# A change to a kernel

A Trainium2 kernel in raw Bass. Each change is traced through the code before it is run; then its result is given, and at the end why.

## The inputs

From the reference program:

~~~python
kernel_name = 'mk_gnn_resnorm_d4_gnn_r8_17ee26'
~~~

The reference program's inputs, by name, type and shape:

~~~text
x: float32 [6250, 64]
src: int32 [200000]
dst: int32 [200000]
edge_attr_32: float32 [200000, 32]
edge_attr_4: float32 [200000, 4]
edge_type_33: int32 [200000]
edge_type_64: int32 [200000]
L0_gnn_w1: float32 [32, 32]
L0_gnn_b1: float32 [32]
L0_gnn_w2: float32 [32, 1024]
L0_gnn_b2: float32 [1024]
L1_gnn_weight: float32 [8, 64, 64]
L1_gnn_w_comp: float32 [64, 8]
L1_gnn_loop_weight: float32 [64, 64]
L1_gnn_bias: float32 [64]
L2_gnn_weight: float32 [64, 64]
L2_gnn_bias: float32 [64]
L3_gnn_relation_emb: float32 [32, 64]
~~~

## The kernel

This version passes the check below. Parts that the changes do not touch are left out, as marked.

~~~python
from contextlib import ExitStack
import concourse.bass as bass
from concourse import mybir
ALU = mybir.AluOpType
ACT = mybir.ActivationFunctionType
F32 = mybir.dt.float32
I32 = mybir.dt.int32
U32 = mybir.dt.uint32
BF16 = mybir.dt.bfloat16
AX = mybir.AxisListType.X
P = 128
N, D, E = 6250, 64, 200000
NC = (N + P - 1) // P
NPAD = NC * P
LAST = N - (NC - 1) * P
EP = 125
ET = E // EP
GS = 2 * P
BG = 8
BT = 2 * BG
NG = -(-(E + NC * (GS - 1)) // GS)
NB = -(-NG // BG)
NB += NB % 2
NG = NB * BG
NT = NG * 2
SLOTS = NG * GS
MUL, HID, SH, NBAS, NREL1 = 16, 32, 4, 8, 64
NREL3 = 32
RA = 48
R_SH, R_SRC, R_LANE, R_COEF = 32, 36, 37, 40
RB = 4
# ... lines 32 to 36 left out
CBITS = (NC - 1).bit_length()
PACK = 24 // CBITS
SEED = 2
class Chain:
    def __init__(self, eng, sem):
        self.eng, self.sem, self.n = eng, sem, 0
    def step(self, ins):
        self.n += 1
        ins.then_inc(self.sem, 1)
    def sync(self):
        self.eng.wait_ge(self.sem, self.n)
    def do(self, ins):
        self.step(ins)
        self.sync()
    def restart(self):
        self.eng.sem_clear(self.sem)
        self.n = 0
def hold(eng, turn, sem, val):
    eng.wait_ge(sem, val)
    eng.sem_inc(turn, 1)
def alloc(nc, ctx):
    def sb(name, shape, dt=F32):
        return ctx.enter_context(nc.sbuf_tensor(name, shape, dt))
# ... lines 60 to 64 left out
def rank_phase(nc, g, x, src, dst, rec_a, rec_b):
    with ExitStack() as ctx:
        sb, ps, sem = alloc(nc, ctx)
# ... lines 68 to 73 left out
        acc = sb("acc", [EP, ET])
# ... lines 75 to 92 left out
        chain_s = sem("rank_chain")
# ... lines 94 to 101 left out
        def _(pool):
# ... lines 103 to 107 left out
            pool.memset(f[:, :, 0:R_LANE], 0.0).then_inc(fill_done, 1)
            pool.memset(f[:, :, R_LANE:R_LANE + 1], -1.0).then_inc(fill_done, 1)
            pool.memset(f[:, :, R_LANE + 1:RA], 0.0).then_inc(fill_done, 1)
# ... lines 111 to 114 left out
        def _(sp):
# ... lines 116 to 126 left out
            with sp.Fori(0, m_a) as m:
                sp.dma_start(ra[:, bass.ds(m, 1), :], fill[:, :]).then_inc(filled, 16)
            with sp.Fori(0, m_b) as m:
                sp.dma_start(rb[:, bass.ds(m, 1), :], fill_b[:, :]).then_inc(filled, 16)
# ... lines 131 to 193 left out
                ch.do(dve.scalar_tensor_tensor(out=g["map"][k][:, :], in0=four[:, :, 1], scalar=float(2 ** CBITS),
                                               in1=four[:, :, 0], op0=ALU.mult, op1=ALU.add))
# ... lines 196 to 203 left out
def scatter_phase(nc, g, ea_t, ea4, type64, type33, w1, b1, w_comp, rec_a, rec_b):
    with ExitStack() as ctx:
        sb, ps, sem = alloc(nc, ctx)
        C = 16
        NBLK = ET // C
        W = C * EP
# ... lines 210 to 219 left out
        rec = [sb(f"rec{q}", [EP, C, RA]) for q in range(2)]
# ... lines 221 to 232 left out
        chain_s = sem("s_chain")
        typed = sem("typed")
        hots = sem("hots")
# ... lines 236 to 238 left out
        turn = sem("s_turn")
        block = ctx.enter_context(nc.Block())
        @block.sync
        def _(sp):
# ... lines 243 to 246 left out
            with sp.Fori(0, NBLK // 2) as it:
                for q in range(2):
                    b = it * 2 + q
                    sp.wait_ge(edges_done, b + 1)
                    sp.dma_start(eat[q][0:HID, :], ea_t[:, bass.ds(b * W, W)]).then_inc(in_loaded[q], 16)
                    sp.dma_start(t64[q][:, :], type64[:, bass.ds(b * W, W)].broadcast_to([NREL1, W])).then_inc(in_loaded[q], 16)
                    sp.wait_ge(sent[q], it * (32 * C) + 16)
                    sp.dma_start(rec[q][:, :, R_SH:R_SH + SH], ea4[:, bass.ds(b * C, C), :]).then_inc(sh_loaded[q], 16)
        @block.gpsimd
        def _(pool):
            for q in range(2):
                pool.dma_start(scrap[:, q, :], b1).then_inc(sent[q], 16)
            with pool.Fori(0, NBLK // 2) as it:
                for q in range(2):
# ... lines 261 to 264 left out
                    for j in range(C):
                        pool.indirect_dma_start(rec_a[:, :], bass.IndirectOffsetOnAxis(ap=slot[q][:, 0, j:j + 1], axis=0),
                                                rec[q][:, j, :], None).then_inc(sent[q], 16)
# ... lines 268 to 272 left out
        def _(pe):
# ... lines 274 to 277 left out
            pe.sem_inc(edges_done, SEED)
            pe.sem_inc(deg_done, 1)
            with pe.Fori(0, NBLK // 2) as it:
                for q in range(2):
# ... lines 282 to 287 left out
                    for j in range(C):
                        ins = pe.matmul(p_coef[q][0:EP, j * NBAS:(j + 1) * NBAS], oht[q][:, j * EP:(j + 1) * EP], wcs[:, :],
                                        start=True, stop=True)
                    ins.then_inc(edges_done, 1)
                    hold(pe, turn, hots, b + 1)
                    for k in range(2):
                        for j in range(C):
                            ins = pe.matmul(p_deg[k][:, 0:NC], ohl[:, k, j, :], ohh[:, k, j, :], start=False,
                                            stop=False, skip_group_check=True)
                    ins.then_inc(deg_done, 1)
        @block.scalar
        def _(act):
            act.sem_inc(acted, 2 * SEED)
            with act.Fori(0, NBLK // 2) as it:
                for q in range(2):
# ... lines 303 to 305 left out
                    act.activation(rec[q][:, :, 0:HID], p_hid[q][0:EP, :, :], ACT.Silu).then_inc(acted, 1)
# ... lines 307 to 309 left out
        def _(dve):
# ... lines 311 to 322 left out
            lane3 = g["row"][0:EP, :].unsqueeze(1).broadcast_to([EP, C, P])
            chunk3 = g["row"][0:EP, 0:NC].unsqueeze(1).broadcast_to([EP, C, NC])
            with dve.Fori(0, NBLK // 2) as it:
                for q in range(2):
# ... lines 327 to 348 left out
                    dve.sem_inc(hots, 1)
# ... lines 350 to 365 left out
def bc(ap, shape):
    return ap.broadcast_to(shape)
# ... lines 368 to 372 left out
def norm_phase(nc, g, upd, scale, table, tag, bias=None, relu=False, extra=None):
    with ExitStack() as ctx:
        sb, ps, sem = alloc(nc, ctx)
# ... lines 376 to 379 left out
        chain_s, var_done, root_done, x_done = both
# ... lines 381 to 414 left out
def times_phase(nc, g, src, weight, width, dst, tag, w=None):
    with ExitStack() as ctx:
        sb, ps, sem = alloc(nc, ctx)
        K = 7
        stage = sb("stage" + tag, [P, K, D])
        turned = sb("turned" + tag, [D, 8, P])
# ... lines 421 to 425 left out
        staged, turn_done, copied, out_done, kept, turn = both
# ... lines 427 to 436 left out
        def _(dve):
            dve.sem_inc(kept, 1)
            with dve.Fori(0, NC // K) as i:
                hold(dve, turn, kept, i + 1)
                dve.tensor_copy(stage[:, :, :], src[:, bass.ds(i * K, K), 0:D]).then_inc(staged, 1)
                hold(dve, turn, out_done, i + 1)
                dve.tensor_copy(dst[:, bass.ds(i * K, K), 0:width],
                                p_out[:, 0:K * width].rearrange("p (k d) -> p k d", d=width)).then_inc(kept, 1)
        @block.tensor
        def _(pe):
            pe.wait_ge(loaded, 16)
            with pe.Fori(0, NC // K) as i:
                hold(pe, turn, staged, i + 1)
                for k in range(K):
                    ins = pe.transpose(p_turn[:, k, :], stage[:, k, :], g["ident"][:, :])
                ins.then_inc(turn_done, 1)
                hold(pe, turn, copied, i + 1)
                for k in range(K):
                    ins = pe.matmul(p_out[:, k * width:(k + 1) * width], turned[:, k, :], w[:, :], start=True, stop=True)
                ins.then_inc(out_done, 1)
        @block.scalar
        def _(act):
            with act.Fori(0, NC // K) as i:
                hold(act, turn, turn_done, i + 1)
                act.activation(turned[:, 0:K, :], p_turn[:, 0:K, :], ACT.Copy).then_inc(copied, 1)
# ... lines 462 to 480 stand in the diff
        sb, ps, sem = alloc(nc, ctx)
        COLS = 4 * MUL * MUL
        w2s = sb("w2s", [HID + 1, COLS])
        rec = [sb(f"l0_rec{q}", [P, BT, RA]) for q in range(2)]
        idx = [sb(f"l0_idx{q}", [P, BT], U32) for q in range(2)]
        hot = [sb(f"l0_hot{q}", [P, BT, P]) for q in range(2)]
        xg = [sb(f"l0_xg{q}", [P, BT, D]) for q in range(2)]
        feat = [sb(f"feat{q}", [P, BT, 6, MUL]) for q in range(2)]
        vec = sb("vec", [P, BT, 3 * MUL])
        hid_t = [sb(f"hid_t{q}", [HID + 1, 4, P]) for q in range(2)]
        prod = [sb(f"prod{k}", [P, 96, MUL]) for k in range(3)]
        red = sb("red", [P, BT, 96])
        msg = sb("msg", [P, BT, D])
        p_turn = ps("l0_turn", [HID, 4, P])
        p_rad = [ps(f"p_rad{q}", [P, COLS]) for q in range(2)]
# ... lines 496 to 504 stand in the diff
        def _(sp):
            sp.dma_start(w2s[0:HID, :], w2).then_inc(loaded, 16)
            sp.dma_start(w2s[HID:HID + 1, :], b2).then_inc(loaded, 16)
            with sp.Fori(0, NB // 2) as it:
                for q in range(2):
                    b = it * 2 + q
                    sp.wait_ge(rec_used, b + 1)
                    sp.dma_start(rec[q][:, :, :].rearrange("p (n k) r -> p n (k r)", k=2),
                                 ra[:, bass.ds(b * BG, BG), :]).then_inc(rec_in[q], 16)
        @block.gpsimd
        def _(pool):
            ch = Chain(pool, pc)
            with pool.Fori(0, NB // 2) as it:
                for q in range(2):
                    b = it * 2 + q
                    hold(pool, turn, rec_in[q], it * 16 + 16)
                    ch.step(pool.tensor_copy(idx[q][:, :], rec[q][:, :, R_SRC]))
                    ch.step(pool.tensor_copy(g["src_a"][:, bass.ds(b * BT, BT)], rec[q][:, :, R_SRC]))
                    ch.step(pool.tensor_copy(g["lane_a"][:, bass.ds(b * BT, BT)], rec[q][:, :, R_LANE]))
                    ch.sync()
# ... lines 525 to 530 stand in the diff
            act.sem_inc(kept, SEED)
            with act.Fori(0, NB) as b:
                for k in range(BT // 4):
                    hold(act, turn, turned, b * (BT // 4) + k + 1)
                    hold(act, turn, rad_done, b * BT + 4 * k + 1)
                    act.activation(hid_t[k % 2][0:HID, :, :], p_turn[:, :, :], ACT.Copy).then_inc(kept, 1)
        @block.tensor
        def _(pe):
            pe.wait_ge(w_done, 1)
            pe.sem_inc(rad_done, 5)
            Q = BT // 4
            def turn_quad(b, q, k):
                hold(pe, turn, kept, b * Q + (k + SEED))
                for j in range(4):
                    ins = pe.transpose(p_turn[:, j, :], rec[q][:, 4 * k + j, 0:HID], g["ident"][:, :])
                ins.then_inc(turned, 1)
            def tile(b, j):
                hold(pe, turn, tile_done, b * BT + (j + 1))
                for h in range(2):
                    ins = pe.matmul(p_rad[j % 2][:, h * 512:(h + 1) * 512], hid_t[j // 4 % 2][:, j % 4, :],
                                    w2s[:, h * 512:(h + 1) * 512], start=True, stop=True)
                ins.then_inc(rad_done, 1)
            def first_tiles(b, q, trip):
                hold(pe, turn, rec_in[q], trip * 16 + 16)
                turn_quad(b, q, 0)
                hold(pe, turn, kept, b * Q + (1 + SEED))
# ... lines 557 to 570 stand in the diff
                    ins = pe.matmul(p_sum[:, j // 2, :], hot[q][:, j, :], msg[:, j, :], start=(j % 2 == 0), stop=(j % 2 == 1))
                ins.then_inc(sum_done, 1)
            first_tiles(0, 0, 0)
            all_blocks(pe, NB, body)
        @block.vector
        def _(dve):
            ch = Chain(dve, chain_s)
            alpha = (2.0 * MUL) ** -0.5
            for q in range(2):
                ch.step(dve.memset(hid_t[q][HID:HID + 1, :, :], 1.0))
            ch.step(dve.memset(acc[:, :, :], 0.0))
            dve.wait_ge(loaded, 32)
            ch.step(dve.tensor_scalar(w2s[:, 0:MUL * MUL], w2s[:, 0:MUL * MUL], alpha, None, ALU.mult))
            ch.step(dve.tensor_scalar(w2s[:, MUL * MUL:COLS], w2s[:, MUL * MUL:COLS], alpha * 3.0 ** -0.5, None, ALU.mult))
            ch.sync()
            ch.restart()
            dve.sem_inc(w_done, 1)
# ... lines 588 to 631 stand in the diff
                                        bc(sh1.unsqueeze(2), [P, BT, MUL, 3]), ALU.mult))
# ... lines 633 to 644 stand in the diff
            ch.do(dve.reciprocal(g["inv_out"][:, :], g["inv_out"][:, :]))
def relation_phase(nc, g, table, rec_a, z):
    with ExitStack() as ctx:
# ... lines 648 to 654 stand in the diff
        coef_in = [sem(f"coef_in{q}") for q in range(2)]
        gathered = [sem(f"l1_gathered{q}") for q in range(2)]
        hot_done, outer_done, sum_done, block_done, turn, chain_s, pc, added = (
            sem("l1_" + n) for n in ("hot_done", "outer_done", "sum_done", "block_done", "turn", "chain", "pool_chain", "added"))
        block = ctx.enter_context(nc.Block())
        ra = rec_a.rearrange("(n p k) r -> p n k r", p=P, k=2)
        @block.sync
        def _(sp):
            with sp.Fori(0, NB // 2) as it:
                for q in range(2):
                    b = it * 2 + q
                    sp.wait_ge(block_done, b + 1)
                    for k in range(2):
                        sp.dma_start(coef[q][:, :, :].rearrange("p (n k) r -> p n k r", k=2)[:, :, k, :],
                                     ra[:, bass.ds(b * BG, BG), k, R_COEF:RA]).then_inc(coef_in[q], 16)
        @block.gpsimd
        def _(pool):
            ch = Chain(pool, pc)
            with pool.Fori(0, NB // 2) as it:
                for q in range(2):
                    b = it * 2 + q
                    hold(pool, turn, block_done, b + 1)
                    ch.do(pool.tensor_copy(idx[q][:, :], g["src_a"][:, bass.ds(b * BT, BT)]))
                    ch.restart()
                    for j in range(BT):
                        pool.indirect_dma_start(xg[q][:, j, :], None, table[:, :],
                                                bass.IndirectOffsetOnAxis(ap=idx[q][:, j:j + 1], axis=0)).then_inc(gathered[q], 16)
# ... lines 682 to 696 stand in the diff
            ch.do(dve.memset(z[:, :, :], 0.0))
            ch.restart()
# ... lines 699 to 730 stand in the diff
        K = NBAS * D // P
        w = sb("basis_w", [P, K, D])
        stage = sb("b_stage", [P, K, P])
        turned = sb("b_turned", [P, K, P])
        p_turn = ps("b_turn", [P, K, P])
        p_out = ps("b_out", [P, D])
        loaded, staged, turn_done, copied, out_done, kept, turn = (sem("b_" + n) for n in (
            "loaded", "staged", "turn_done", "copied", "out_done", "kept", "turn"))
# ... lines 739 to 744 left out
        def _(dve):
            dve.sem_inc(kept, 1)
            with dve.Fori(0, NC) as i:
                hold(dve, turn, kept, i + 1)
                dve.tensor_copy(stage[:, :, :].rearrange("p k d -> p (k d)").unsqueeze(1), z[:, bass.ds(i, 1), :]).then_inc(staged, 1)
                hold(dve, turn, out_done, i + 1)
                at = acc[:, bass.ds(i, 1), :]
                dve.tensor_tensor(at, at, p_out[:, :].unsqueeze(1), ALU.add).then_inc(kept, 1)
        @block.tensor
        def _(pe):
            pe.wait_ge(loaded, 16)
            with pe.Fori(0, NC) as i:
                hold(pe, turn, staged, i + 1)
                for k in range(K):
                    ins = pe.transpose(p_turn[:, k, :], stage[:, k, :], g["ident"][:, :])
                ins.then_inc(turn_done, 1)
                hold(pe, turn, copied, i + 1)
                for k in range(K):
                    ins = pe.matmul(p_out[:, :], turned[:, k, :], w[:, k, :], start=(k == 0), stop=(k == K - 1))
                ins.then_inc(out_done, 1)
        @block.scalar
        def _(act):
            with act.Fori(0, NC) as i:
                hold(act, turn, turn_done, i + 1)
                act.activation(turned[:, :, :], p_turn[:, :, :], ACT.Copy).then_inc(copied, 1)
def bias_phase(nc, g, bias, row, tag):
    with ExitStack() as ctx:
        _, _, sem = alloc(nc, ctx)
# ... lines 773 to 778 left out
def spread_phase(nc, g, table, acc):
    with ExitStack() as ctx:
        sb, ps, sem = alloc(nc, ctx)
        idx = [sb(f"l2_idx{q}", [P, BT], U32) for q in range(2)]
        hot = [sb(f"l2_hot{q}", [P, BT, P]) for q in range(2)]
        xg = [sb(f"l2_xg{q}", [P, BT, D]) for q in range(2)]
        p_sum = [ps(f"l2_sum{q}", [P, BG, D]) for q in range(2)]
        gathered = [sem(f"l2_gathered{q}") for q in range(2)]
        hot_done, sum_done, added, turn, chain_s, pc = (
            sem("l2_" + n) for n in ("hot_done", "sum_done", "added", "turn", "chain", "pool_chain"))
        block = ctx.enter_context(nc.Block())
        @block.gpsimd
        def _(pool):
            ch = Chain(pool, pc)
            with pool.Fori(0, NB // 2) as it:
                for q in range(2):
# ... lines 795 to 798 left out
                    for j in range(BT):
                        pool.indirect_dma_start(xg[q][:, j, :], None, table[:, :],
                                                bass.IndirectOffsetOnAxis(ap=idx[q][:, j:j + 1], axis=0)).then_inc(gathered[q], 16)
        @block.tensor
        def _(pe):
            pe.sem_inc(sum_done, SEED)
            with pe.Fori(0, NB // 2) as it:
                for q in range(2):
# ... lines 807 to 810 left out
                    for j in range(BT):
                        ins = pe.matmul(p_sum[q][:, j // 2, :], hot[q][:, j, :], xg[q][:, j, :], start=(j % 2 == 0),
                                        stop=(j % 2 == 1))
                    ins.then_inc(sum_done, 1)
        @block.vector
        def _(dve):
            ch = Chain(dve, chain_s)
            ch.do(dve.memset(acc[:, :, :], 0.0))
            ch.restart()
            dve.sem_inc(added, SEED)
            lane3 = bc(g["row"][:, :].unsqueeze(1), [P, BT, P])
            with dve.Fori(0, NB // 2) as it:
                for q in range(2):
                    b = it * 2 + q
                    dve.wait_ge(sum_done, b + 1)
# ... lines 826 to 833 stand in the diff
    with ExitStack() as ctx:
        _, _, sem = alloc(nc, ctx)
        chain_s, rooted, degreed, h_done, stored = (sem("sc_" + n) for n in ("chain", "rooted", "degreed", "h_done", "stored"))
        block = ctx.enter_context(nc.Block())
        @block.vector
        def _(dve):
            ch = Chain(dve, chain_s)
            ch.do(dve.tensor_scalar(g["stat"][:, :], g["deg"][1][:, :], 1.0, None, ALU.add))
# ... lines 842 to 855 left out
def in_norm_phase(nc, g):
    with ExitStack() as ctx:
        _, _, sem = alloc(nc, ctx)
        chain_s = sem("in_chain")
# ... lines 860 to 865 left out
def add_phase(nc, acc, h, tag):
    with ExitStack() as ctx:
        _, _, sem = alloc(nc, ctx)
# ... lines 869 to 871 left out
        def _(dve):
            dve.tensor_tensor(acc[:, :, :], acc[:, :, :], h[:, :, :], ALU.add).then_inc(done, 1)
            dve.wait_ge(done, 1)
def load_src_order(nc, g, rec_b, rel_emb, rel_tab, rel_t):
    with ExitStack() as ctx:
        sb, ps, sem = alloc(nc, ctx)
        rec = sb("b_rec", [P, NG, 2, RB])
        sq = sb("rel_sq", [NREL3, D])
        p_rel = ps("p_rel", [D, NREL3])
        rec_in, rel_in, chain_s, squared, rooted, turned = (sem("ld_" + n) for n in (
# ... lines 882 to 884 left out
        def _(sp):
            sp.dma_start(rel_tab[:, 0:D], rel_emb).then_inc(rel_in, 16)
            sp.dma_start(rec[:, :, :, :].rearrange("p n k r -> p n (k r)"),
                         rec_b.rearrange("(n p k) r -> p n (k r)", p=P, k=2)).then_inc(rec_in, 16)
        @block.tensor
        def _(pe):
            pe.wait_ge(rel_in, 16)
            pe.transpose(p_rel[:, :], rel_tab[:, 0:D], g["ident"][0:NREL3, 0:NREL3]).then_inc(turned, 1)
# ... lines 893 to 897 left out
        def _(dve):
# ... lines 899 to 904 left out
            dve.wait_ge(turned, 1)
            ch.step(dve.tensor_copy(rel_t[:, :], p_rel[:, :]))
            dve.wait_ge(rec_in, 16)
# ... lines 908 to 913 left out
def point_phase(nc, g, tab, table, tag):
    with ExitStack() as ctx:
        sb, ps, sem = alloc(nc, ctx)
# ... lines 917 to 920 left out
        chain_s, squared, rooted, warped, done = both
# ... lines 922 to 960 left out
def hop_phase(nc, g, tab, rel_tab, table, acc, tag):
    with ExitStack() as ctx:
        sb, ps, sem = alloc(nc, ctx)
        W, Q = 2 * BT, BT // 2
        NW = NT // W
        idx = [sb(f"h_idx{q}" + tag, [P, W], U32) for q in range(2)]
        hot = [sb(f"h_hot{q}" + tag, [P, W, P]) for q in range(2)]
# ... lines 968 to 974 left out
        v1, v2 = sb("v1" + tag, [P, W, D]), sb("v2" + tag, [P, BT, D])
        sc = sb("sc" + tag, [P, 38, W])
# ... lines 977 to 980 left out
        p_sum = ps("h_sum" + tag, [P, 2 * BG, D])
        gathered = [sem(f"h_gathered{q}" + tag) for q in range(2)]
# ... lines 983 to 989 left out
        def _(pool):
            ch = Chain(pool, pc)
            with pool.Fori(0, NW // 2) as it:
                for q in range(2):
# ... lines 994 to 996 left out
                    for j in range(W):
                        pool.indirect_dma_start(tg[q][:, j, :], None, table[:, :],
                                                bass.IndirectOffsetOnAxis(ap=idx[q][:, j:j + 1], axis=0)).then_inc(gathered[q], 16)
                    ch.restart()
        @block.tensor
        def _(pe):
            def turn_quad(b, q, k):
# ... lines 1004 to 1007 left out
                for j in range(4):
                    ins = pe.transpose(p_rturn[:, j, :], rhot[q][:, 4 * k + j, :], g["ident_b"][:, :])
                ins.then_inc(turned, 1)
            def pick(b, q):
                hold(pe, turn, hot_done, b + 1)
                turn_quad(b, q, 0)
                for k in range(Q):
                    if k < Q - 1:
                        turn_quad(b, q, k + 1)
                    hold(pe, turn, kept, b * Q + (k + 1 + SEED))
                    hold(pe, turn, taken, b * Q + (k + 1))
                    if k % 2 == 0:
                        chunk = chunks(pe, g["map"][1], b * (2 * BG // PACK) + k // 2)
                    for m in range(2):
                        for j in (2 * m, 2 * m + 1):
                            pe.matmul(p_head[k % 2][:, j, 0:T_USED], hot_t[k % 2][:, j, :],
                                      tab[:, bass.ds(chunk[2 * (k % 2) + m], 1), 0:T_USED], start=True, stop=True)
# ... lines 1025 to 1032 stand in the diff
                    if j % BT == 0:
                        hold(pe, turn, relu_done, b * 2 + (j // BT + 1))
                    ins = pe.matmul(p_sum[:, j // 2, :], hot[q][:, j, :], v1[:, j, :], start=(j % 2 == 0), stop=(j % 2 == 1))
                ins.then_inc(sum_done, 1)
            pick(0, 0)
            all_blocks(pe, NW, body)
        NORM, T, INV, A1, A2, HV, VV = 0, 2, 4, 6, 8, 10, 14
        ROOTS_IN, ROOTS, SUB_IN, SUB, LOG_IN, LOG = 34, 36, 30, 31, 32, 33
        @block.scalar
        def _(act):
            def keep(b, k):
                hold(act, turn, turned, b * Q + (k + 1))
                act.activation(hot_t[k % 2][:, :, :], p_turn[k % 2][:, :, :], ACT.Copy).then_inc(copied, 1)
                act.activation(rhot_t[k % 2][:, :, :], p_rturn[:, :, :], ACT.Copy).then_inc(copied, 1)
                act.wait_ge(copied, 2)
                act.sem_clear(copied)
                act.sem_inc(kept, 1)
            def quad(b, q, k):
                if k < Q - 1:
                    keep(b, k + 1)
                hold(act, turn, picked, b * Q + (k + 1))
                act.activation(hg[q][:, 4 * k:4 * k + 4, :], p_head[k % 2][:, :, 0:T_USED], ACT.Copy).then_inc(copied, 1)
                act.activation(rg[q][:, 4 * k:4 * k + 4, :], p_rel[:, :, 0:D + 2], ACT.Copy).then_inc(copied, 1)
# ... lines 1056 to 1079 stand in the diff
                    act.activation(v1[:, z, :], v1[:, z, :], ACT.Relu).then_inc(relu_done, 1)
            act.sem_inc(kept, SEED)
            act.sem_inc(taken, 1)
            keep(0, 0)
            for k in range(Q):
                quad(0, 0, k)
            all_blocks(act, NW, body)
        @block.vector
        def _(dve):
# ... lines 1089 to 1091 left out
            dve.sem_inc(tails_used, SEED)
            dve.sem_inc(added, 1)
            lane3 = bc(g["row"][:, :].unsqueeze(1), [P, W, P])
            rel3 = bc(g["row"][:, 0:NREL3].unsqueeze(1), [P, W, NREL3])
            tt, ts, stt = dve.tensor_tensor, dve.tensor_scalar, dve.scalar_tensor_tensor
            MUL_, ADD, SUB_ = ALU.mult, ALU.add, ALU.subtract
            def hots(q, b):
                cols = bass.ds(b * W, W)
                ch.step(tt(hot[q][:, :, :], lane3, bc(g["lane_b"][:, cols].unsqueeze(2), [P, W, P]), ALU.is_equal))
                ch.step(tt(rhot[q][:, :, :], rel3, bc(g["rel_b"][:, cols].unsqueeze(2), [P, W, NREL3]), ALU.is_equal))
                ch.sync()
                dve.sem_inc(hot_done, 1)
            def with_relation(q, vec, out, half):
                z = slice(half * BT, half * BT + BT)
                ch.do(tt(v2[:, :, 0:NREL3], vec[:, z, T_REL:T_REL + NREL3], rhot[q][:, z, :], MUL_))
                ch.do(dve.tensor_reduce(out[:, z], v2[:, :, 0:NREL3], AX, ADD))
            def tails(q, it):
# ... lines 1109 to 1115 stand in the diff
                ch.step(dve.tensor_copy(sc[:, NORM + 1, :], r[:, :, D + 1]))
                ch.step(dve.tensor_copy(sc[:, VV, :], t[:, :, T_SQ]))
                ch.step(dve.tensor_copy(sc[:, VV + 1, :], r[:, :, D]))
# ... lines 1119 to 1127 stand in the diff
                        z = slice(half * BT, half * BT + BT)
                        def S(i):
                            return sc[:, i, z]
                        def S2(i):
                            return sc[:, i:i + 2, z]
                        def E(c):
                            return h[:, z, c]
                        def B2(a):
                            return bc(a.unsqueeze(1), [P, 2, BT])
                        if ch.n > 1:
                            dve.wait_ge(chain_s, ch.n - 1)
                        ch.step(f(S, S2, E, B2, z))
                op(lambda S, S2, E, B2, z: dve.reciprocal(S2(INV), S2(NORM)))
                op(lambda S, S2, E, B2, z: ts(S(13), E(T_S), TINY, None, ALU.max))
                op(lambda S, S2, E, B2, z: dve.reciprocal(S(13), S(13)))
# ... lines 1143 to 1150 stand in the diff
                op(lambda S, S2, E, B2, z: tt(S2(T), S2(T), S2(T), MUL_))
                op(lambda S, S2, E, B2, z: tt(S2(16), S2(16), B2(E(T_ALPHA)), MUL_))
                op(lambda S, S2, E, B2, z: ts(S2(16), S2(16), 2.0, 1.0, MUL_, ADD))
                op(lambda S, S2, E, B2, z: tt(S2(20), S2(T), B2(E(T_P2)), MUL_))
                op(lambda S, S2, E, B2, z: tt(S2(18), S2(16), S2(T), ADD))
                op(lambda S, S2, E, B2, z: tt(S2(20), S2(20), S2(16), ADD))
# ... lines 1157 to 1186 left out
                op(lambda S, S2, E, B2, z: stt(out=S(25), in0=tr[q][:, z], scalar=2.0, in1=S(VV), op0=MUL_, op1=ADD))
                op(lambda S, S2, E, B2, z: stt(out=S(29), in0=S(29), scalar=2.0, in1=S(22), op0=MUL_, op1=ADD))
                op(lambda S, S2, E, B2, z: tt(S(23), S(23), S(28), MUL_))
                op(lambda S, S2, E, B2, z: tt(S(29), S(29), S(27), MUL_))
                op(lambda S, S2, E, B2, z: tt(S(25), S(25), S(VV + 1), ADD))
                op(lambda S, S2, E, B2, z: tt(S(29), S(29), S(23), ADD))
                op(lambda S, S2, E, B2, z: ts(S(ROOTS_IN + 1), S(25), 1e-24, None, ALU.max))
# ... lines 1194 to 1200 stand in the diff
                op(lambda S, S2, E, B2, z: ts(S(34), S(34), 1.0 - 0.004, 1.0, MUL_, ALU.min))
                op(lambda S, S2, E, B2, z: tt(S2(27), S2(27), B2(S(34)), MUL_))
                op(lambda S, S2, E, B2, z: tt(S(36), S(34), S(34), MUL_))
                op(lambda S, S2, E, B2, z: tt(S2(16), S2(27), S2(A1), MUL_))
                op(lambda S, S2, E, B2, z: tt(S2(18), S2(27), S2(A2), MUL_))
                op(lambda S, S2, E, B2, z: tt(S(29), S(29), S(36), MUL_))
                op(lambda S, S2, E, B2, z: tt(S(16), S(16), S(17), ADD))
# ... lines 1208 to 1251 left out
                for half in range(2):
                    z = slice(half * BT, half * BT + BT)
                    ch.step(tt(v1[:, z, :], h[:, z, 0:D], bc(sc[:, 16, z].unsqueeze(2), big), MUL_))
                    for vec, c in ((t, 18), (r, 19)):
                        ch.do(tt(v2[:, :, :], vec[:, z, 0:D], bc(sc[:, c, z].unsqueeze(2), big), MUL_))
# ... lines 1257 to 1269 stand in the diff
            all_blocks(dve, NW, body)
def unit_phase(nc, g, acc, ent, tab, tag):
    with ExitStack() as ctx:
        sb, ps, sem = alloc(nc, ctx)
# ... lines 1274 to 1276 left out
        chain_s, squared, rooted = both
# ... lines 1278 to 1299 left out
        _, _, sem = alloc(nc, ctx)
# ... lines 1301 to 1307 left out
def run(nc, x, src, dst, ea_t, ea4, type33, type64, w1, b1, w2, b2, wt, w_comp, loop_w, bias1, w_l2, bias2, rel_emb, out):
# ... lines 1309 to 1313 left out
    with ExitStack() as top:
        sb, _, _ = alloc(nc, top)
        g = {"nc": nc, "top": top, "sems": {}, "x": sb("x_nodes", [P, NC, D]), "row": sb("row", [P, P]), "lane": sb("lane", [P, 1]),
             "ident": sb("ident", [P, P]), "inv_out": sb("inv_out", [P, NC]), "map": [None, sb("map1", [1, NG // PACK], I32)]}
        acc = sb("acc_nodes", [P, NC, D])
# ... lines 1319 to 1399 left out
~~~

## The check

Each version is built for the chip and then run in the instruction-level simulator with its race detector on. The run must end, and the outputs must be finite and agree with the reference within bounds. A version can fail by a data race, a semaphore race, a deadlock, NaN or inf, wrong values, a read of memory that it has not written, or a refusal by the build. The simulator fills memory that was never written with NaN and refuses most reads of bytes that still belong to an earlier tile. The race detector takes semaphore waits and drains, with what follows from them, as order. Queue order serves between TensorE's matmuls and transposes, except in the row-tile case below; on another engine it does not order a compute instruction's write after an earlier compute instruction's read, whatever the distance. It also counts as data races, when nothing orders them, two engines on one PSUM bank and 32-partition quadrant, reads included; two matmuls from different row tiles of one tiling mode into one bank and quadrant; and two Pool instructions in which different Q7 cores both read or both write the same 16 partitions, the cores being counted from each operand's start partition. A wait on an engine's compute instruction covers its earlier compute instructions. Most reads of SBUF or PSUM bytes last written under another tensor's name are refused, padding included.

## Change 1, to the kernel above

~~~diff
--- before.py
+++ after.py
@@ -462,19 +462,18 @@
 def all_blocks(eng, blocks, body):
     with eng.Fori(0, blocks // 2 - 1) as it:
         for q in range(2):
-            body(it * 2 + q, q, it, True)
+            body(it * 2 + q, q, it, 2)
     for q in range(2):
-        body(blocks - 2 + q, q, blocks // 2 - 1, q == 0)
+        body(blocks - 2 + q, q, blocks // 2 - 1, 1 - q)
 def chunks(eng, gmap, word):
     v = eng.value_load(gmap[0:1, bass.ds(word, 1)], min_val=0, max_val=2 ** (CBITS * PACK) - 1)
-    return [eng.bass.s_assert_within((v >> (CBITS * f)) & (2 ** CBITS - 1), 0, NC - 1,
-                                     skip_runtime_bounds_check_because="the map's entries are made with a minimum with NC - 1")
-            for f in range(PACK)]
-def add_groups(dve, ch, gmap, word, groups, acc, part):
-    for k in range(groups):
-        if k % PACK == 0:
-            chunk = chunks(dve, gmap, word + k // PACK)
-        at = acc[:, bass.ds(chunk[k % PACK], 1), :]
+    at = [eng.bass.s_assert_within((v >> (CBITS * f)) & (2 ** CBITS - 1), 0, NC - 1,
+                                   skip_runtime_bounds_check_because="the map's entries are made with a minimum with NC - 1")
+          for f in range(PACK)]
+    return [eng.snap(a) for a in at]
+def add_groups(dve, ch, chunk, acc, part):
+    for k, c in enumerate(chunk):
+        at = acc[:, bass.ds(c, 1), :]
         ch.do(dve.tensor_tensor(at, at, part(k), ALU.add))
 def product_phase(nc, g, x, w2, b2, rec_a, acc):
     with ExitStack() as ctx:
@@ -496,9 +495,9 @@
         p_sum = ps("l0_sum", [P, BG, D])
         loaded, rec_in = sem("l0_loaded"), [sem(f"rec_in{q}") for q in range(2)]
         gathered = [sem(f"l0_gathered{q}") for q in range(2)]
-        turned, kept, rad_done, tile_done, msg_done, sum_done, rec_used, w_done, turn, chain_s, pc = (
+        turned, kept, rad_done, tile_done, msg_done, sum_done, rec_used, w_done, turn, chain_s, pc, feat_done = (
             sem("l0_" + n) for n in ("turned", "kept", "rad_done", "tile_done", "msg_done", "sum_done",
-                                     "rec_used", "w_done", "turn", "chain", "pool_chain"))
+                                     "rec_used", "w_done", "turn", "chain", "pool_chain", "feat_done"))
         block = ctx.enter_context(nc.Block())
         ra = rec_a.rearrange("(n p k) r -> p n (k r)", p=P, k=2)
         @block.sync
@@ -525,6 +524,21 @@
                     for j in range(BT):
                         pool.indirect_dma_start(xg[q][:, j, :], None, x[:, :],
                                                 bass.IndirectOffsetOnAxis(ap=idx[q][:, j:j + 1], axis=0)).then_inc(gathered[q], 16)
+                    hold(pool, turn, gathered[q], it * (16 * BT) + 16 * BT)
+                    f, r = feat[q], rec[q]
+                    x0 = xg[q][:, :, 0:MUL]
+                    x1 = xg[q][:, :, MUL:D].rearrange("p t (u i) -> p t u i", i=3)
+                    sh0, sh1 = r[:, :, R_SH:R_SH + 1], r[:, :, R_SH + 1:R_SH + SH]
+                    v4 = vec[:, :, :].rearrange("p t (u i) -> p t u i", i=3)
+                    ch.step(pool.tensor_tensor(v4, x1, bc(sh1.unsqueeze(2), [P, BT, MUL, 3]), ALU.mult))
+                    ch.step(pool.tensor_tensor(f[:, :, 0, :], x0, bc(sh0, [P, BT, MUL]), ALU.mult))
+                    ch.step(pool.tensor_copy(f[:, :, 2, :], x0))
+                    for i in range(3):
+                        ch.step(pool.tensor_tensor(f[:, :, 3 + i, :], x1[:, :, :, i], bc(sh0, [P, BT, MUL]), ALU.mult))
+                    ch.sync()
+                    ch.do(pool.tensor_tensor(f[:, :, 1, :], v4[:, :, :, 0], v4[:, :, :, 1], ALU.add))
+                    ch.do(pool.tensor_tensor(f[:, :, 1, :], f[:, :, 1, :], v4[:, :, :, 2], ALU.add))
+                    pool.sem_inc(feat_done, 1)
                     ch.restart()
         @block.scalar
         def _(act):
@@ -557,14 +571,14 @@
                 tile(b, 0)
                 turn_quad(b, q, 1)
                 tile(b, 1)
-            def body(b, q, it, more):
+            def body(b, q, it, left):
                 for j in range(2, BT):
                     if j % 4 == 0:
                         hold(pe, turn, kept, b * Q + (j // 4 + 1 + SEED))
                     tile(b, j)
                     if j % 4 == 0 and j + 4 < BT:
                         turn_quad(b, q, j // 4 + 1)
-                if more:
+                if left:
                     first_tiles(b + 1, 1 - q, it + q)
                 hold(pe, turn, msg_done, b + 1)
                 for j in range(BT):
@@ -588,44 +602,40 @@
             lane3 = bc(g["row"][:, :].unsqueeze(1), [P, BT, P])
             dve.sem_inc(tile_done, SEED)
             dve.sem_inc(rec_used, SEED)
-            def prepare(q, trip):
-                dve.wait_ge(gathered[q], trip * (16 * BT) + 16 * BT)
-                f, r = feat[q], rec[q]
-                x0 = xg[q][:, :, 0:MUL]
-                x1 = xg[q][:, :, MUL:D].rearrange("p t (u i) -> p t u i", i=3)
-                sh0, sh1 = r[:, :, R_SH:R_SH + 1], r[:, :, R_SH + 1:R_SH + SH]
-                v4 = vec[:, :, :].rearrange("p t (u i) -> p t u i", i=3)
-                ch.step(dve.tensor_tensor(v4, x1, bc(sh1.unsqueeze(2), [P, BT, MUL, 3]), ALU.mult))
-                ch.step(dve.tensor_tensor(f[:, :, 0, :], x0, bc(sh0, [P, BT, MUL]), ALU.mult))
-                ch.step(dve.tensor_copy(f[:, :, 2, :], x0))
-                for i in range(3):
-                    ch.step(dve.tensor_tensor(f[:, :, 3 + i, :], x1[:, :, :, i], bc(sh0, [P, BT, MUL]), ALU.mult))
-                ch.step(dve.tensor_tensor(hot[q][:, :, :], lane3, bc(r[:, :, R_LANE:R_LANE + 1], [P, BT, P]), ALU.is_equal))
+            def hots(q, trip):
+                dve.wait_ge(rec_in[q], trip * 16 + 16)
+                ch.step(dve.tensor_tensor(hot[q][:, :, :], lane3, bc(rec[q][:, :, R_LANE:R_LANE + 1], [P, BT, P]), ALU.is_equal))
+            def products(b, q, j):
+                dve.wait_ge(rad_done, b * BT + (j + 1 + 5))
+                w = p_rad[j % 2][:, :].rearrange("p (a w u) -> p a w u", a=4, u=MUL)
+                f, o = feat[q], prod[j % 3]
+                ch.step(dve.tensor_tensor(o[:, 0:48, :].rearrange("p (a w) u -> p a w u", a=3), w[:, 0:3],
+                                          bc(f[:, j, 0:3, :].unsqueeze(2), [P, 3, MUL, MUL]), ALU.mult))
+                ch.step(dve.tensor_tensor(o[:, 48:96, :].rearrange("p (w i) u -> p w i u", i=3),
+                                          bc(w[:, 3].unsqueeze(2), [P, MUL, 3, MUL]),
+                                          bc(f[:, j, 3:6, :].unsqueeze(1), [P, MUL, 3, MUL]), ALU.mult))
+            def reduce(j, behind):
+                dve.wait_ge(chain_s, ch.n - behind)
+                ch.step(dve.tensor_reduce(red[:, j, :], prod[j % 3][:, :, :], AX, ALU.add))
+            def first_tiles(b, q):
+                dve.wait_ge(feat_done, b + 1)
+                products(b, q, 0)
+                products(b, q, 1)
+                dve.wait_ge(chain_s, ch.n - 2)
+                dve.sem_inc(tile_done, 1)
+                reduce(0, 2)
                 dve.wait_ge(chain_s, ch.n - 1)
-                ch.do(dve.tensor_reduce(f[:, :, 1, :], v4, AX, ALU.add))
-            def body(b, q, it, more):
-                f, r = feat[q], rec[q]
-                def reduce(j):
-                    dve.wait_ge(chain_s, ch.n - (2 if j < BT - 1 else 0))
-                    ch.step(dve.tensor_reduce(red[:, j, :], prod[j % 3][:, :, :], AX, ALU.add))
-                for j in range(BT):
-                    dve.wait_ge(rad_done, b * BT + (j + 1 + 5))
-                    w = p_rad[j % 2][:, :].rearrange("p (a w u) -> p a w u", a=4, u=MUL)
-                    o = prod[j % 3]
-                    ch.step(dve.tensor_tensor(o[:, 0:48, :].rearrange("p (a w) u -> p a w u", a=3), w[:, 0:3],
-                                              bc(f[:, j, 0:3, :].unsqueeze(2), [P, 3, MUL, MUL]), ALU.mult))
-                    ch.step(dve.tensor_tensor(o[:, 48:96, :].rearrange("p (w i) u -> p w i u", i=3),
-                                              bc(w[:, 3].unsqueeze(2), [P, MUL, 3, MUL]),
-                                              bc(f[:, j, 3:6, :].unsqueeze(1), [P, MUL, 3, MUL]), ALU.mult))
-                    if j:
-                        reduce(j - 1)
-                        dve.wait_ge(chain_s, ch.n - 1)
-                    else:
-                        ch.sync()
+                dve.sem_inc(tile_done, 1)
+            def body(b, q, it, left):
+                for j in range(2, BT):
+                    products(b, q, j)
+                    reduce(j - 1, 2)
+                    dve.wait_ge(chain_s, ch.n - 1)
                     dve.sem_inc(tile_done, 1)
-                reduce(BT - 1)
+                reduce(BT - 1, 0)
+                chunk = [c for w in range(BG // PACK) for c in chunks(dve, g["map"][0], b * (BG // PACK) + w)]
                 ch.sync()
-                sh1 = r[:, :, R_SH + 1:R_SH + SH]
+                sh1 = rec[q][:, :, R_SH + 1:R_SH + SH]
                 m1 = msg[:, :, MUL:D].rearrange("p t (w i) -> p t w i", i=3)
                 ch.step(dve.tensor_tensor(msg[:, :, 0:MUL], red[:, :, 0:MUL], red[:, :, MUL:2 * MUL], ALU.add))
                 ch.do(dve.tensor_tensor(m1, bc(red[:, :, 32:48].unsqueeze(3), [P, BT, MUL, 3]),
@@ -633,12 +643,15 @@
                 dve.sem_inc(rec_used, 1)
                 ch.do(dve.tensor_tensor(msg[:, :, MUL:D], msg[:, :, MUL:D], red[:, :, 48:96], ALU.add))
                 dve.sem_inc(msg_done, 1)
-                if more:
-                    prepare(1 - q, it + q)
+                if left:
+                    hots(1 - q, it + q)
+                    first_tiles(b + 1, 1 - q)
                 dve.wait_ge(sum_done, b + 1)
-                add_groups(dve, ch, g["map"][0], b * (BG // PACK), BG, acc, lambda k: p_sum[:, k:k + 1, :])
+                add_groups(dve, ch, chunk, acc, lambda k: p_sum[:, k:k + 1, :])
                 ch.restart()
-            prepare(0, 0)
+            hots(0, 0)
+            first_tiles(0, 0)
+            ch.sync()
             ch.restart()
             all_blocks(dve, NB, body)
             ch.do(dve.tensor_scalar(g["inv_out"][:, :], g["deg"][1][:, :], 1.0, None, ALU.max))
@@ -648,7 +661,7 @@
         sb, ps, sem = alloc(nc, ctx)
         idx = [sb(f"l1_idx{q}", [P, BT], U32) for q in range(2)]
         coef = [sb(f"coef{q}", [P, BT, NBAS]) for q in range(2)]
-        hot = sb("l1_hot", [P, BT, P])
+        hot = [sb(f"l1_hot{q}", [P, BT, P]) for q in range(2)]
         xg = [sb(f"l1_xg{q}", [P, BT, D]) for q in range(2)]
         outer = [sb(f"outer{h}", [P, 2, NBAS, D]) for h in range(2)]
         p_sum = [ps(f"l1_sum{h}", [P, NBAS * D]) for h in range(2)]
@@ -682,15 +695,17 @@
         @block.tensor
         def _(pe):
             pe.sem_inc(sum_done, SEED)
-            with pe.Fori(0, NB) as b:
-                hold(pe, turn, hot_done, b + 1)
-                for k in range(BG):
-                    hold(pe, turn, outer_done, b * BG + k + 1)
-                    hold(pe, turn, added, b * BG + k + 1)
-                    for j in range(2):
-                        ins = pe.matmul(p_sum[k % 2][:, :], hot[:, 2 * k + j, :],
-                                        outer[k % 2][:, j, :, :].rearrange("p b d -> p (b d)"), start=(j == 0), stop=(j == 1))
-                    ins.then_inc(sum_done, 1)
+            with pe.Fori(0, NB // 2) as it:
+                for q in range(2):
+                    b = it * 2 + q
+                    hold(pe, turn, hot_done, b + 1)
+                    for k in range(BG):
+                        hold(pe, turn, outer_done, b * BG + (k + 1))
+                        hold(pe, turn, added, b * BG + (k + 1))
+                        for j in range(2):
+                            ins = pe.matmul(p_sum[k % 2][:, :], hot[q][:, 2 * k + j, :],
+                                            outer[k % 2][:, j, :, :].rearrange("p b d -> p (b d)"), start=(j == 0), stop=(j == 1))
+                        ins.then_inc(sum_done, 1)
         @block.vector
         def _(dve):
             ch = Chain(dve, chain_s)
@@ -699,32 +714,41 @@
             dve.sem_inc(block_done, SEED)
             dve.sem_inc(added, SEED)
             lane3 = bc(g["row"][:, :].unsqueeze(1), [P, BT, P])
-            with dve.Fori(0, NB // 2) as it:
-                for q in range(2):
-                    b = it * 2 + q
-                    def add(k):
-                        if k % PACK == 0:
-                            chunk[:] = chunks(dve, g["map"][0], b * (BG // PACK) + k // PACK)
-                        dve.wait_ge(sum_done, b * BG + k + 1 + SEED)
-                        at = z[:, bass.ds(chunk[k % PACK], 1), :]
-                        ch.do(dve.tensor_tensor(at, at, p_sum[k % 2][:, :].unsqueeze(1), ALU.add))
+            def hots(q, b):
+                ch.do(dve.tensor_tensor(hot[q][:, :, :], lane3, bc(g["lane_a"][:, bass.ds(b * BT, BT)].unsqueeze(2), [P, BT, P]),
+                                        ALU.is_equal))
+                dve.sem_inc(hot_done, 1)
+            def body(b, q, it, left):
+                chunk = []
+                def add(k):
+                    dve.wait_ge(sum_done, b * BG + (k + 1 + SEED))
+                    at = z[:, bass.ds(chunk[k], 1), :]
+                    ch.step(dve.tensor_tensor(at, at, p_sum[k % 2][:, :].unsqueeze(1), ALU.add))
+                dve.wait_ge(gathered[q], it * (16 * BT) + 16 * BT)
+                dve.wait_ge(coef_in[q], it * 32 + 32)
+                for k in range(BG):
+                    two = slice(2 * k, 2 * k + 2)
+                    ch.step(dve.tensor_tensor(outer[k % 2][:, :, :, :], bc(coef[q][:, two, :].unsqueeze(3), [P, 2, NBAS, D]),
+                                              bc(xg[q][:, two, :].unsqueeze(2), [P, 2, NBAS, D]), ALU.mult))
+                    if k % PACK == 0:
+                        chunk.extend(chunks(dve, g["map"][0], b * (BG // PACK) + k // PACK))
+                    ch.sync()
+                    dve.sem_inc(outer_done, 1)
+                    if k >= 2:
                         dve.sem_inc(added, 1)
-                    ch.do(dve.tensor_tensor(hot[:, :, :], lane3, bc(g["lane_a"][:, bass.ds(b * BT, BT)].unsqueeze(2), [P, BT, P]),
-                                            ALU.is_equal))
-                    dve.sem_inc(hot_done, 1)
-                    dve.wait_ge(gathered[q], it * (16 * BT) + 16 * BT)
-                    dve.wait_ge(coef_in[q], it * 32 + 32)
-                    chunk = []
-                    for k in range(BG):
-                        two = slice(2 * k, 2 * k + 2)
-                        ch.do(dve.tensor_tensor(outer[k % 2][:, :, :, :], bc(coef[q][:, two, :].unsqueeze(3), [P, 2, NBAS, D]),
-                                                bc(xg[q][:, two, :].unsqueeze(2), [P, 2, NBAS, D]), ALU.mult))
-                        dve.sem_inc(outer_done, 1)
-                        if k:
-                            add(k - 1)
-                    add(BG - 1)
-                    ch.restart()
-                    dve.sem_inc(block_done, 1)
+                    if k:
+                        add(k - 1)
+                dve.sem_inc(block_done, 1)
+                if left:
+                    hots(1 - q, b + 1)
+                ch.sync()
+                add(BG - 1)
+                ch.sync()
+                dve.sem_inc(added, 2)
+                ch.restart()
+            hots(0, 0)
+            ch.restart()
+            all_blocks(dve, NB, body)
 def basis_phase(nc, g, z, wt, acc):
     with ExitStack() as ctx:
         sb, ps, sem = alloc(nc, ctx)
@@ -826,8 +850,9 @@
                     ch.do(dve.tensor_tensor(hot[q][:, :, :], lane3,
                                             bc(g["lane_a"][:, bass.ds(b * BT, BT)].unsqueeze(2), [P, BT, P]), ALU.is_equal))
                     dve.sem_inc(hot_done, 1)
+                    chunk = [c for w in range(BG // PACK) for c in chunks(dve, g["map"][0], b * (BG // PACK) + w)]
                     dve.wait_ge(sum_done, b + 1 + SEED)
-                    add_groups(dve, ch, g["map"][0], b * (BG // PACK), BG, acc, lambda k: p_sum[q][:, k:k + 1, :])
+                    add_groups(dve, ch, chunk, acc, lambda k: p_sum[q][:, k:k + 1, :])
                     ch.restart()
                     dve.sem_inc(added, 1)
 def scale_phase(nc, g, h, table):
@@ -1025,8 +1050,8 @@
                     for j in range(4):
                         ins = pe.matmul(p_rel[:, j, 0:D + 2], rhot_t[k % 2][:, j, :], rel_tab[:, :], start=True, stop=True)
                     ins.then_inc(picked, 1)
-            def body(b, q, it, more):
-                if more:
+            def body(b, q, it, left):
+                if left:
                     pick(b + 1, 1 - q)
                 hold(pe, turn, added, b + 1)
                 for j in range(W):
@@ -1056,24 +1081,25 @@
                 act.wait_ge(copied, 2)
                 act.sem_clear(copied)
                 act.sem_inc(taken, 1)
-            def body(b, q, it, more):
+            def body(b, q, it, left):
                 def quads(*ks):
-                    if more:
-                        if ks[0] == 0:
-                            keep(b + 1, 0)
+                    if left:
                         for k in ks:
                             quad(b + 1, 1 - q, k)
+                if left:
+                    keep(b + 1, 0)
+                quads(0)
                 hold(act, turn, asked, b * 6 + 1)
                 act.activation(sc[:, T:T + 2, :], sc[:, NORM:NORM + 2, :], ACT.Tanh).then_inc(told, 1)
-                quads(0)
+                quads(1, 2)
                 hold(act, turn, asked, b * 6 + 2)
                 act.activation(sc[:, ROOTS:ROOTS + 2, :], sc[:, ROOTS_IN:ROOTS_IN + 2, :], ACT.Sqrt).then_inc(told, 1)
-                quads(1, 2)
+                quads(3)
                 hold(act, turn, asked, b * 6 + 3)
                 act.activation(sc[:, SUB, :], sc[:, SUB_IN, :], ACT.Sqrt).then_inc(told, 1)
                 hold(act, turn, asked, b * 6 + 4)
                 act.activation(sc[:, LOG, :], sc[:, LOG_IN, :], ACT.Ln).then_inc(told, 1)
-                quads(3, 4, 5, 6, 7)
+                quads(4, 5, 6, 7)
                 for half in range(2):
                     z = slice(half * BT, half * BT + BT)
                     hold(act, turn, asked, b * 6 + 5 + half)
@@ -1109,7 +1135,7 @@
                 dve.wait_ge(gathered[q], it * (16 * W) + 16 * W)
                 for half in range(2):
                     with_relation(q, tg[q], tr[q][:, :], half)
-            def heads(q, b):
+            def heads(q, b, meanwhile=lambda: None):
                 dve.wait_ge(taken, b * Q + (Q + 1))
                 h, t, r = hg[q], tg[q], rg[q]
                 ch.step(dve.tensor_copy(sc[:, NORM, :], t[:, :, T_NORM]))
@@ -1119,9 +1145,13 @@
                 for half in range(2):
                     z = slice(half * BT, half * BT + BT)
                     with_relation(q, h, sc[:, HV + 1, :], half)
-                    ch.do(tt(v2[:, :, :], h[:, z, 0:D], t[:, z, 0:D], MUL_))
-                    ch.do(dve.tensor_reduce(sc[:, HV, z], v2[:, :, :], AX, ADD))
-            def body(b, q, it, more):
+                    ch.step(tt(v2[:, :, :], h[:, z, 0:D], t[:, z, 0:D], MUL_))
+                    meanwhile()
+                    ch.sync()
+                    ch.step(dve.tensor_reduce(sc[:, HV, z], v2[:, :, :], AX, ADD))
+                    meanwhile()
+                    ch.sync()
+            def body(b, q, it, left):
                 h, t, r = hg[q], tg[q], rg[q]
                 def op(f):
                     for half in range(2):
@@ -1143,8 +1173,6 @@
                 op(lambda S, S2, E, B2, z: tt(S2(NORM), S2(NORM), B2(S(13)), MUL_))
                 ch.sync()
                 dve.sem_inc(asked, 1)
-                if more:
-                    hots(1 - q, b + 1)
                 dve.wait_ge(told, b * 4 + 1)
                 op(lambda S, S2, E, B2, z: tt(S2(INV), S2(T), S2(INV), MUL_))
                 op(lambda S, S2, E, B2, z: tt(S2(16), S2(INV), S2(HV), MUL_))
@@ -1194,7 +1222,7 @@
                 op(lambda S, S2, E, B2, z: ts(S(ROOTS_IN), S(29), TINY * TINY, None, ALU.max))
                 ch.sync()
                 dve.sem_inc(asked, 1)
-                if more:
+                if left:
                     tails(1 - q, it + q)
                 dve.wait_ge(told, b * 4 + 2)
                 op(lambda S, S2, E, B2, z: dve.reciprocal(S2(34), S2(ROOTS)))
@@ -1257,13 +1285,22 @@
                         ch.do(tt(v1[:, z, :], v1[:, z, :], v2[:, :, :], ADD))
                     dve.sem_inc(asked, 1)
                 dve.sem_inc(tails_used, 1)
-                if more:
-                    heads(1 - q, b + 1)
+                chunk = []
+                def load_chunks():
+                    chunk.extend(chunks(dve, g["map"][1], b * (2 * BG // PACK) + len(chunk) // PACK))
+                if left:
+                    heads(1 - q, b + 1, load_chunks)
+                else:
+                    for _ in range(2 * BG // PACK):
+                        load_chunks()
                 dve.wait_ge(sum_done, b + 1)
-                add_groups(dve, ch, g["map"][1], b * (2 * BG // PACK), 2 * BG, acc, lambda k: p_sum[:, k:k + 1, :])
+                if left == 2:
+                    hots(q, b + 2)
+                add_groups(dve, ch, chunk, acc, lambda k: p_sum[:, k:k + 1, :])
                 ch.restart()
                 dve.sem_inc(added, 1)
-            hots(0, 0)
+            for q in range(2):
+                hots(q, q)
             tails(0, 0)
             heads(0, 0)
             ch.restart()
~~~

### Trace

1. Hunks in order.
   - `all_blocks` passes 2 in the loop and `1 - q` in the tail. `chunks` snaps its four values. `add_groups` takes a ready list.
   - product: new semaphore `feat_done`. Pool builds `feat` and `vec`. The DVE code splits into `hots`, `products`, `reduce`, `first_tiles`, `body`.
   - relation: `hot` becomes two buffers, and `added` is incremented one trip later. spread: chunks load before the wait.
   - hop: ACT quads regroup as 0 / 1,2 / 3 / 4–7. `heads` takes `meanwhile`. `hots` runs two blocks ahead.

2. Constants. `CBITS` = 6 and `PACK` = 4. NG is 831, rounded to 832; NB = 104, NT = 1664. In hop W = 32, Q = 8, NW = 52. `BG // PACK` = 2 loads give 8 chunks, and `2 * BG // PACK` = 4 loads give 16. The loop covers blocks up to NB-3, and the tail has left = 1, then 0.

3. Product, Pool operands. Every tensor of the new `feat` and `vec` steps is fp32 SBUF from partition 0 with at most three free dims, so no PSUM is touched and each core keeps its own 16 partitions. `vec` is written, then `ch.sync()` precedes its first read. `f[:, :, 1, :]` is written by one `ch.do` and updated by a second, so the stale-read case between Pool instructions does not arise. All six rows 0..5 of `feat` are written before `feat_done`.

4. Could Pool overwrite `feat[q]` for block b+2 while DVE still multiplies block b? Pool first holds `rec_in[q]`. That DMA waits `rec_used >= b+3`. The seed is 2, so body b must have incremented, and its increment follows all products and a sync. Closed for `feat`.
   In reverse, is `rec[q]` refilled before Pool has read `R_SH`? DVE's `first_tiles` waits `feat_done, b + 1` before body b increments `rec_used`, so Pool's reads are done.

5. The removed DVE wait on `gathered` also protected `xg` and `idx`. Pool now holds `gathered[q]` at `it*256 + 256`, sixteen DMAs of 16. It issues the next gather into `xg[q]` only after its own reads have been waited for. The lane read in `hots` waits `rec_in[q]` itself.

6. DVE tiles in product. `rad_done` is seeded with 5, so tile j of block b brings it to 16b+j+6, the value in `products`.
   - Block 0: products 0 and 1 give four chain steps. `wait_ge(chain_s, ch.n - 2)` finishes products 0, then `tile_done` rises to 3. PE tile 2 waits 3 and may write `p_rad[0]`. `reduce(0, 2)` is step five. The wait at n-1 covers products 1 and releases tile 3.
   - Body: j = 2 writes `prod[2]`. `reduce(1, 2)` waits 0 after the restart; is `prod[1]` complete? The `ch.sync()` before the first restart, and the `ch.do` in `add_groups` later, complete it.
   - j = 3 rewrites `prod[0]` with reduce(0) complete. j = 4 rewrites `prod[1]`: the n-1 wait at j = 3 covers reduce(1).
   - j = 15: `reduce(BT - 1, 0)` waits for everything, and a sync follows before the next `first_tiles` takes `prod[0]` and `red`.

7. Deadlock in product? DVE now waits for tiles 0 and 1 of b+1 before `sum_done`. PE issues `first_tiles(b + 1...)` before holding `msg_done`. Its tile 0 needs `tile_done` 16(b+1)+1, which is tile 14's release, and tile 1 needs tile 15's; both came in body b. Pool needs only `rec_in` for b+1, released by body b-1. No cycle. `hot[1-q]` was last read by PE in block b-1, whose `sum_done` DVE had awaited.

8. Relation, counted by hand. PE group T = 8b+k waits `added >= T+1` with seed 2, so it needs T-1 real increments.
   - k = 0 and 1: none. k = 2: the sync completes add(0), then one increment. k = 7 gives the sixth, covering add(5).
   - Group 7 needs 8b+6 real increments, which are present. add(7) runs, then a sync and `sem_inc(added, 2)` make 8. Next block's group 0 needs 8b+7.
   - Is the `p_sum` bank reused early? Each increment comes after the add's `ch.sync()`.
   - Two adds on one `z` chunk are separated by the sync of the next k, and add(7) by its own.
   - `outer[k % 2]` is rewritten after add(k-2) waited for PE's group.

9. `block_done` is now raised before add(7). It guards `coef`, `xg` and `idx`. Their last DVE read, outer 7, is synced, and the gather is complete. `hot[1-q]` is written while PE may still read `hot[q]`, the other buffer. The extra hot buffer costs 8 KiB; the full space total cannot be formed from the printed lines, but `z` at 98 KiB plus the visible tiles stays well under the usable size.

10. Spread only moves register loads ahead of the wait; the map is not written in that phase.

11. Hop, ACT. Quad 0 of b+1 now writes `hg[1-q]` and `rg[1-q]` before `hold(act, turn, asked, b * 6 + 1)`. Does DVE still read that buffer from block b-1? ACT ended body b-1 by holding `asked` at (b-1)*6+6. DVE raises that after the last `ch.do` that uses `t` and `r`. The later `heads` reads the other buffer. Closed by that hold, not by the one passed over.

12. Could ACT's new early wait hang? quad(b+1, 0) needs PE's pick of b+1, which needs `hot_done` b+2. The start gives two hots; body b-1 adds one for b+1 after `sum_done`. DVE needs nothing more from ACT there. In the tail, left = 1 makes none, since NW-1 was made in body NW-3. The quads sum to eight, so `taken` reaches the value `heads` awaits.

13. `hots(q, b + 2)` overwrites `hot[q]` and `rhot[q]`. PE's turns and sum matmuls of block b precede `sum_done` b+1. DVE's `rhot[q]` reads in tails and heads of b came in body b-1, synced. tails(b+1) uses `rhot[1-q]`.

14. `meanwhile` runs four times, giving words 4b..4b+3 and 16 chunks; the else branch loads the same four. With the hots block removed between `asked` and `told`, a preceding `ch.sync()` still stands. Sixteen snapped values stay live on DVE; the Trainium skill does not say how many registers there are.

15. Weighing: no unordered access or unmet wait was found. The riskiest new access is ACT's early write of `hg[1-q]`, closed by the `asked` hold at the end of the previous body. Register pressure from the snaps remains as doubt. The forecast is that the version passes.

Verdict before the run: it passes the check (chance of passing: 80 in 100).

### Result

The version passed the check.

## Why change 1 passed

A near version failed with a data race:

~~~text
RaceCondition: Single-core race (core 0)
READ(basis_sums) without proper synchronization with prior op WRITE(basis_sums) which is DVE instruction #9869, but this READ is only synchronized with DVE instructions through #9868.
Prior Instruction I-3956 : DVE TensorTensor out=[dt.float32@basis_sums_set:R[DVE_tmp_3965][[25088, 128], [1, 512]]] in=[dt.float32@basis_sums_set:R[DVE_tmp_3965][[25088, 128], [1, 512]], dt.float32@l1_sum0_set:[[512, 128], [1, 512]]] op=AluOpType.add  update:S[l1_chain]++1
[cut]
~~~

From that version to this one:

~~~diff
--- before.py
+++ after.py
@@ -742,4 +742,5 @@
                 if left:
                     hots(1 - q, b + 1)
+                ch.sync()
                 add(BG - 1)
                 ch.sync()
~~~

The easiest place to break is relation's `body`. `add` now uses `ch.step` where the earlier kernel used `ch.do`, so a sum into `z` is no longer waited for at once. Two groups may select the same chunk of `z`, so each add must wait for the previous one.

Inside the loop, add(k-2) is completed by the `ch.sync()` of trip k, before add(k-1). For add(7), the line is the `ch.sync()` just before `add(BG - 1)`. In blocks with `left` nonzero, `hots(1 - q, b + 1)` also does this, because its `ch.do` waits for the whole chain. `all_blocks` gives the last block `1 - q` = 0, so there the hots call is skipped and only the bare `ch.sync()` remains.

The near version lacks exactly that line. Its message gives a WRITE of `basis_sums` by a TensorTensor add that reads `l1_sum0`, so k is even. A following READ is ordered only through #9868, one short of #9869. The pair is likely add(6) and add(7) of the last block; the message does not print the reading instruction.

The rule comes from the check and that message: queue order on DVE does not stand for a wait. The Trainium skill's Vector engine page likewise says the DRAIN does not make a same-engine read-after-write safe.

On a chip. No chip run of this version is shown, and a pass in the simulator leaves that open.

The trace in hindsight. The forecast was right. Step 8 decided it, with "separated by the sync of the next k, and add(7) by its own". It did not say that in the last block, with `left` = 0, this sync is the only protection.

Step 6 is false in "is step five". `hots(0, 0)` comes first and takes one chain step, and the products take four, so `reduce(0, 2)` is step six. Its waits are relative to `ch.n` and hold either way.

Step 9 left the space total open and step 14 the number of registers; the build and run settle both for this version. Step 10 rests on the map not being written, and the phase is printed only in part.

To carry over. When a waited accumulate is turned into one that is only issued, find the wait before every next accumulate into possibly the same slice. Check also the last block, where a conditional call that happened to wait is skipped.
